# Attention residual bias rows: built once per batch on the Scalar engine, kept in DRAM, and added to the residual rows by accumulating DMAs

A Trainium2 kernel in raw Bass, reviewed for correctness before it was run.

## The reference

~~~python
import numpy as np
import jax
import jax.numpy as jnp
def _softmax(x, axis=-1):
    return jax.nn.softmax(x, axis=axis)
def _gelu(x):
    return jax.nn.gelu(x, approximate=True)
def _silu(x):
    return jax.nn.silu(x)
def _sigmoid(x):
    return jax.nn.sigmoid(x)
def _layernorm(x, axis=-1, eps=1e-05):
    m = jnp.mean(x, axis=axis, keepdims=True)
    v = jnp.var(x, axis=axis, keepdims=True)
    return (x - m) / jnp.sqrt(v + eps)
def _scatter_add(tgt, idx, src, axis=0):
    return tgt.at[idx].add(src)
def _segment_sum(src, seg, n):
    return jax.ops.segment_sum(src, seg, n)
kernel_name = 'mk_adaln_d1_jaxref_r4_08cac4'
def setup_inputs(seed: int=0):
    np.random.seed(seed)
    _w = jnp.asarray
    def _L0_attn_setup():
        import jax, jax.numpy as jnp
        import numpy as np
        ROPE_DIM = 64
        GN_GROUPS = 32
        GN_CHANNELS = 512
        GN_EPS = 1e-05
        def rope_rotate(x):
            T = x.shape[-2]
            inv_freq = 1.0 / 10000.0 ** (jnp.arange(0, ROPE_DIM, 2, dtype=jnp.float32) / ROPE_DIM)
            freqs = jnp.arange(T, dtype=jnp.float32)[:, None] * inv_freq[None, :]
            freqs = jnp.repeat(freqs, 2, axis=-1)
            cos, sin = (jnp.cos(freqs), jnp.sin(freqs))
            xr = x[..., :ROPE_DIM]
            x1, x2 = (xr[..., 0::2], xr[..., 1::2])
            rot = jnp.stack((-x2, x1), axis=-1).reshape(xr.shape)
            xr = xr * cos + rot * sin
            return jnp.concatenate([xr, x[..., ROPE_DIM:]], axis=-1)
        def group_norm_rows(x2d, weight, bias):
            N, Cc = x2d.shape
            xg = x2d.reshape(N, GN_GROUPS, Cc // GN_GROUPS)
            mu = xg.mean(-1, keepdims=True)
            var = xg.var(-1, keepdims=True)
            xn = ((xg - mu) * jax.lax.rsqrt(var + GN_EPS)).reshape(N, Cc)
            return xn * weight + bias
        def _reference_tuple_inner(X, S_n, W_Q, hh_b, gn_weight, gn_bias):
            B, T, _ = X.shape
            Q = jax.nn.relu(rope_rotate(X @ W_Q))
            H = jnp.tanh(Q + hh_b)
            C = H.shape[-1]
            out = group_norm_rows(H.reshape(-1, C), gn_weight, gn_bias).reshape(B, T, C)
            out = jnp.swapaxes(out, -2, -1).reshape(B, T, C)
            return (out, S_n)
        key = jax.random.key(seed)
        ks = jax.random.split(key, 4)
        B, T, I, C = (2, 1024, 512, 512)
        X = jax.random.normal(ks[0], (B, T, I), dtype=jnp.float32)
        S_n = jnp.zeros((B, C), dtype=jnp.float32)
        W_Q = jax.random.normal(ks[1], (I, C), dtype=jnp.float32) / I
        hh_b = jax.random.normal(ks[2], (C,), dtype=jnp.float32) * 0.02
        gn_weight = jnp.ones((C,), dtype=jnp.float32)
        gn_bias = jnp.zeros((C,), dtype=jnp.float32)
        return {'X': X, 'S_n': S_n, 'W_Q': W_Q, 'hh_b': hh_b, 'gn_weight': gn_weight, 'gn_bias': gn_bias}
    _L0_attn_in = _L0_attn_setup()
    def _L0_ffn_setup():
        import jax, jax.numpy as jnp
        import numpy as np
        HIDDEN = 512
        INTER = 1376
        LUT_SIZE = 16
        def _ghost_linear(x, idx, lut):
            w = lut[idx]
            return jnp.einsum('bsh,oh->bso', x, w)
        key = jax.random.key(seed)
        k_x, k_lut, k_g, k_u, k_d = jax.random.split(key, 5)
        x = jax.random.normal(k_x, (2, 1024, HIDDEN), dtype=jnp.float32)
        lut = jax.random.normal(k_lut, (LUT_SIZE,), dtype=jnp.float32) * 0.02
        gate_idx = jax.random.randint(k_g, (INTER, HIDDEN), 0, LUT_SIZE, dtype=jnp.int32)
        up_idx = jax.random.randint(k_u, (INTER, HIDDEN), 0, LUT_SIZE, dtype=jnp.int32)
        down_idx = jax.random.randint(k_d, (HIDDEN, INTER), 0, LUT_SIZE, dtype=jnp.int32)
        return {'x': x, 'lut': lut, 'gate_idx': gate_idx, 'up_idx': up_idx, 'down_idx': down_idx}
    _L0_ffn_in = _L0_ffn_setup()
    _L0_c = _w((lambda *s: np.random.randn(*s).astype(np.float32) * 0.05)(2, 512))
    _L0_wmod = _w((lambda *s: np.random.randn(*s).astype(np.float32) * 0.05)(512, 6 * 512) * 512 ** (-0.5))
    _d = {'L0_attn_X': _L0_attn_in['X'], 'L0_attn_S_n': _L0_attn_in['S_n'], 'L0_attn_W_Q': _L0_attn_in['W_Q'], 'L0_attn_hh_b': _L0_attn_in['hh_b'], 'L0_attn_gn_weight': _L0_attn_in['gn_weight'], 'L0_attn_gn_bias': _L0_attn_in['gn_bias'], 'L0_ffn_lut': _L0_ffn_in['lut'], 'L0_ffn_gate_idx': _L0_ffn_in['gate_idx'], 'L0_ffn_up_idx': _L0_ffn_in['up_idx'], 'L0_ffn_down_idx': _L0_ffn_in['down_idx'], 'L0_c': _L0_c, 'L0_wmod': _L0_wmod}
    _x0 = _d['L0_attn_X']
    _d['L0_attn_X'] = jax.random.normal(jax.random.fold_in(jax.random.key(seed), 1), (2, 2048, 512), dtype=_x0.dtype)
    del _x0
    return _d
def reference(L0_attn_X, L0_attn_S_n, L0_attn_W_Q, L0_attn_hh_b, L0_attn_gn_weight, L0_attn_gn_bias, L0_ffn_lut, L0_ffn_gate_idx, L0_ffn_up_idx, L0_ffn_down_idx, L0_c, L0_wmod):
    def _L0_attn_ref(X, S_n, W_Q, hh_b, gn_weight, gn_bias):
        import jax, jax.numpy as jnp
        import numpy as np
        ROPE_DIM = 64
        GN_GROUPS = 32
        GN_CHANNELS = 512
        GN_EPS = 1e-05
        def rope_rotate(x):
            T = x.shape[-2]
            inv_freq = 1.0 / 10000.0 ** (jnp.arange(0, ROPE_DIM, 2, dtype=jnp.float32) / ROPE_DIM)
            freqs = jnp.arange(T, dtype=jnp.float32)[:, None] * inv_freq[None, :]
            freqs = jnp.repeat(freqs, 2, axis=-1)
            cos, sin = (jnp.cos(freqs), jnp.sin(freqs))
            xr = x[..., :ROPE_DIM]
            x1, x2 = (xr[..., 0::2], xr[..., 1::2])
            rot = jnp.stack((-x2, x1), axis=-1).reshape(xr.shape)
            xr = xr * cos + rot * sin
            return jnp.concatenate([xr, x[..., ROPE_DIM:]], axis=-1)
        def group_norm_rows(x2d, weight, bias):
            N, Cc = x2d.shape
            xg = x2d.reshape(N, GN_GROUPS, Cc // GN_GROUPS)
            mu = xg.mean(-1, keepdims=True)
            var = xg.var(-1, keepdims=True)
            xn = ((xg - mu) * jax.lax.rsqrt(var + GN_EPS)).reshape(N, Cc)
            return xn * weight + bias
        def _reference_tuple_inner(X, S_n, W_Q, hh_b, gn_weight, gn_bias):
            B, T, _ = X.shape
            Q = jax.nn.relu(rope_rotate(X @ W_Q))
            H = jnp.tanh(Q + hh_b)
            C = H.shape[-1]
            out = group_norm_rows(H.reshape(-1, C), gn_weight, gn_bias).reshape(B, T, C)
            out = jnp.swapaxes(out, -2, -1).reshape(B, T, C)
            return (out, S_n)
        return _reference_tuple_inner(X, S_n, W_Q, hh_b, gn_weight, gn_bias)[0]
    def _L0_ffn_ref(x, lut, gate_idx, up_idx, down_idx):
        import jax, jax.numpy as jnp
        import numpy as np
        HIDDEN = 512
        INTER = 1376
        LUT_SIZE = 16
        def _ghost_linear(x, idx, lut):
            w = lut[idx]
            return jnp.einsum('bsh,oh->bso', x, w)
        gate = _ghost_linear(x, gate_idx, lut)
        up = _ghost_linear(x, up_idx, lut)
        h = jax.nn.silu(gate) * up
        return _ghost_linear(h, down_idx, lut)
    x = L0_attn_X
    mod = (_silu(L0_c) @ L0_wmod).reshape(L0_c.shape[0], 6, 1, -1)
    sa, ca, ga, sb, cb, gb = (mod[:, 0], mod[:, 1], mod[:, 2], mod[:, 3], mod[:, 4], mod[:, 5])
    ga = (2 * (ga >= 0) - 1) * jnp.maximum(jnp.abs(ga), 0.25)
    gb = (2 * (gb >= 0) - 1) * jnp.maximum(jnp.abs(gb), 0.25)
    h = _layernorm(x, axis=-1) * (1 + ca) + sa
    x = x + ga * _L0_attn_ref(h, L0_attn_S_n, L0_attn_W_Q, L0_attn_hh_b, L0_attn_gn_weight, L0_attn_gn_bias)
    h = _layernorm(x, axis=-1) * (1 + cb) + sb
    x = x + gb * _L0_ffn_ref(h, L0_ffn_lut, L0_ffn_gate_idx, L0_ffn_up_idx, L0_ffn_down_idx)
    return x
_drawn_inputs = setup_inputs
def setup_inputs(seed=0):
    import zlib
    import numpy as np
    out = dict(_drawn_inputs(seed))
    spreads = {'L0_attn_S_n': (0.0, 0.1),
     'L0_attn_gn_weight': (1.0, 0.2),
     'L0_attn_gn_bias': (0.0, 0.341)}
    factors = {}
    for name, (base, spread) in spreads.items():
        noise = np.random.default_rng([zlib.crc32(name.encode()), seed]).standard_normal(out[name].shape)
        drawn = base * np.exp(spread * noise) if base else spread * noise
        out[name] = jnp.asarray(drawn.astype(out[name].dtype))
    for name, factor in factors.items():
        out[name] = (out[name] * factor).astype(out[name].dtype)
    return out
~~~

## The kernel before

This version passed the check below.

Parts that the change does not touch are left out, as marked.

~~~python
from contextlib import ExitStack, contextmanager
import numpy as np
import concourse.bass as bass
from concourse import mybir
F32 = mybir.dt.float32
F16 = mybir.dt.float16
I32 = mybir.dt.int32
ALU = mybir.AluOpType
ACT = mybir.ActivationFunctionType
AX = mybir.AxisListType.X
RMAX = bass.bass_isa.ReduceOp.max
P = 128
BATCH, T, C = 2, 2048, 512
BLK = 512
A = BLK // P
K = C // P
NB = T // BLK
F = 1376
J = -(-F // P)
F_LAST = F - (J - 1) * P
GRP, GSZ = 32, 16
ROPE = 64
S = 2
G = BATCH * NB // S
LUT = 16
EPS = 1e-5
RSQRT_SEED = float(0x5F3759DF)
EXP1 = float(1 << 23)
SA, CA, GA, SB, CB, GB = range(6)
NCH = 3 * J
AHEAD = 4
SUMMED = AHEAD * NB + 6
POOL_PAIRS = 2
V, HALF = LUT // 2, P // 2
IDX_BUFS = 6
SPLIT = ((0, 0), (0, 1), (1, 0))
class Steps:
# ... lines 38 to 42 left out
    def wait(self):
        self.eng.wait_ge(self.sem, self.base + self.n)
    def step(self, ins):
        self.mark(ins)
        self.wait()
    @contextmanager
    def loop(self, first, end, per):
        start = self.base + self.n
        with self.eng.Fori(first, end) as i:
            self.base, self.n = start + (i - first) * per, 0
            yield i
            assert self.n == per, self.n
        self.base, self.n = start + (end - first) * per, 0
def reach(eng, sem, value):
    if not isinstance(value, int) or value > 0:
        eng.wait_ge(sem, value)
def build(nc, x, wq, hh_b, gn_w, gn_b, lut, idx, idx2, c_t, wmod, cos, sin, out):
    x2_dram = nc.dram_tensor("x2_dram", (BATCH, NB, P, A * C), F32, kind="Internal").ap()
    x_toks = x.rearrange("b (m a p) n -> b m p a n", p=P, a=A)
    x2_rows = x2_dram.rearrange("b m p (q n) -> b m p q n", q=A)
    out_rows = out.rearrange("b (m p q) n -> b m p q n", p=P, q=A)
    with ExitStack() as ctx:
        def sb(name, shape, dt):
            return ctx.enter_context(nc.sbuf_tensor(name, shape, dt))
        def sem(name):
            return ctx.enter_context(nc.semaphore(name))
        w_all = sb("w_all", [P, 2 * NCH * BLK], F16)
        W = [w_all[:, h * NCH * BLK:(h + 1) * NCH * BLK] for h in range(2)]
        MOD_AT = (0, 8, NCH, 16, NCH + 16, NCH + 24)
        DIAG_AT = 24
        mod_w = [w_all[:, at * BLK:at * BLK + 2 * K * C].bitcast(F32).rearrange("p (k n) -> p k n", k=K)
                 for at in MOD_AT]
        diag = w_all[:, DIAG_AT * BLK:DIAG_AT * BLK + V * P].rearrange("p (v n) -> p v n", v=V)
        hid = [sb(f"hid{h}", [P, J * S * BLK], F16) for h in range(2)]
        h2 = [sb(f"h2_{h}", [P, S, K, BLK], F16) for h in range(2)]
        work = sb("work", [P, 2 * A * C], F32)
        H = work[:, 0:A * C].rearrange("p (a n) -> p a n", a=A)
        hq_all = work[:, A * C:2 * A * C].bitcast(F16)
        hq = [hq_all[:, h * K * BLK:(h + 1) * K * BLK].rearrange("p (k n) -> p k n", k=K) for h in range(2)]
        R = [sb(f"R{i}", [P, A * C], F32) for i in range(2)]
# ... lines 83 to 85 left out
        WQ = [sb(f"WQ{h}", [P, K, C], F16) for h in range(2)]
        cosT = sb("cosT", [P, T // P * (ROPE // 2)], F32)
        sinT = sb("sinT", [P, T // P * (ROPE // 2)], F32)
        hhS = sb("hhS", [P, C], F32)
        gaB = sb("gaB", [P, BATCH, C], F32)
        gbB = sb("gbB", [P, BATCH, C], F32)
        sg = sb("sg", [P, S, BLK], F32)
        ident = sb("ident", [P, P], F32)
        vec = sb("vec", [P, 5, K, BATCH], F32)
        gnw = sb("gnw", [P, K], F32)
        gnb = sb("gnb", [P, K], F32)
        cT = sb("cT", [P, K, BATCH], F32)
        lutS = sb("lutS", [P, LUT], F32)
        lutH = sb("lutH", [P, 2, LUT], F32)
        lut16 = sb("lut16", [P, LUT], F16)
        lutQ = sb("lutQ", [P, 2, LUT // 2], F32)
        esel = sb("esel", [P, P // 2], F32)
        entry = sb("entry", [P, V], F32)
        lutD = sb("lutD", [P, LUT // 2], F32)
        st = sb("st", [P, A, 6], F32)
        mv = sb("mv", [P, A, 2], F32)
        ls = sb("ls", [P, 5, A], F32)
        gs = sb("gs", [P, 4, A * GRP], F32)
        col = sb("col", [P, 16], F32)
        hd = sb("hd", [P, S, BLK], F32)
        ps = ctx.enter_context(nc.psum_tensor("ps", [P, 8 * BLK], F32))
        def bank(i):
            return ps[:, i * BLK:(i + 1) * BLK]
        GU, TB, QY = (0, 1, 2, 3), (4, 5), (6, 7)
        def part(t, i):
            return t[:, i * BLK:(i + 1) * BLK]
        onehot = [hid[i][:, 0:LUT * BLK].rearrange("p (v h n) -> p v h n", v=V, h=2) for i in range(2)]
        idx16 = [hid[i % 2][:, (LUT + i - i % 2) * BLK:(LUT + i - i % 2 + 2) * BLK]
                 .rearrange("p (h n) -> p h n", h=2) for i in range(IDX_BUFS)]
        h2_f32 = h2[0].rearrange("p s k n -> p (s k n)").bitcast(F32)
        bias_rows = [[part(h2_f32, i) for i in range(2)],
                     [hid[i][:, (J - 1) * S * BLK:].bitcast(F32) for i in range(2)]]
        idx_sel = [h32[:, i].bitcast(I32) for i in range(2)]
        bit = [sq[:, i].bitcast(I32) for i in range(2)]
        mask = [xa[:, i].bitcast(I32) for i in range(3)]
        pairs = [[part(work, g) for g in range(8)], [part(R[g // 4], g % 4) for g in range(8)]]
        (c_wqmax, c_wqall, c_sq, c_isq, c_s, c_is, c_sh, c_kappa, c_kappa2, c_e, c_tmp) = \
            (col[:, i:i + 1] for i in range(11))
        def idx_loaded(w, par):
            return 8 * (w - par - SUMMED) + 16
        x_in = sem("x_in"); x_in_h = sem("x_in_h"); rows_in = [sem("rows_in0"), sem("rows_in1")]
        wq_in = sem("wq_in"); const_in = sem("const_in"); rope_in = sem("rope_in")
        mod_in = [sem(f"mod_in{s}") for s in range(6)]
        idx_in = [sem("idx_in0"), sem("idx_in1")]
        x2_out = sem("x2_out"); x2_rest = sem("x2_rest"); y_out = [sem("y_out0"), sem("y_out1")]
        id_zero = sem("id_zero"); id_ready = sem("id_ready"); wq_all = sem("wq_all")
        dstep = sem("dstep")
        silu_c = sem("silu_c"); vec_mm = sem("vec_mm"); row_mm = sem("row_mm")
        vec_ready = sem("vec_ready"); row_ready = sem("row_ready")
        wq_max = sem("wq_max"); wq_ready = sem("wq_ready")
        ln_stats = sem("ln_stats"); xn_ready = sem("xn_ready"); xt_ready = sem("xt_ready")
        h32_ready = sem("h32_ready"); hi_ready = sem("hi_ready"); lo_ready = sem("lo_ready")
        q_ready = sem("q_ready"); q_taken = sem("q_taken"); pre_tanh = sem("pre_tanh"); tanh_ready = sem("tanh_ready")
        centered = sem("centered"); squared = sem("squared"); sq_summed = sem("sq_summed")
        g_ready = sem("g_ready"); gt_ready = sem("gt_ready"); x2_ready = sem("x2_ready")
        lut_split = sem("lut_split"); esel_ready = sem("esel_ready"); diag_ready = sem("diag_ready")
        idx_used = sem("idx_used"); idx16_in = [sem(f"idx16_in{i}") for i in range(IDX_BUFS)]
        onehot_ready = sem("onehot_ready"); w_sum = sem("w_sum")
        rows_bias = sem("rows_bias"); rows_added = sem("rows_added")
        bit_ready = sem("bit_ready"); w_hi = sem("w_hi"); pool_pairs = sem("pool_pairs")
        pairs_ready = sem("pairs_ready"); w_built = sem("w_built")
        gu_ready = sem("gu_ready"); silu_ready = sem("silu_ready"); hd_ready = sem("hd_ready")
        hid_hi_ready = sem("hid_hi_ready"); hid_ready = sem("hid_ready")
        y_ready = sem("y_ready"); o_ready = sem("o_ready")
        block = ctx.enter_context(nc.Block())
        SELECT_AFTER = [u * 7 // 4 for u in range(NCH - SUMMED)]
        LN_A = [0, 1, 2, 3, 8, 9, 10, 11]
        LN_B = [4, 5, 6, 7, 12, 13, 14, 15]
        R_A = [0, 1, 2, 3, 6, 7, 8, 9]
        R_D = [4, 5, 10, 11, 12, 13, 14, 15]
        @block.sync
        def _(sp):
            def load_x(src, m, tile=xa):
                reach(sp, xt_ready, K * m if tile is xa else 0)
                sp.dma_start(tile[:], src).then_inc(x_in if tile is xa else x_in_h, 16)
            def load_idx(w, par):
                reach(sp, idx_used, w - 1 - SUMMED)
                sp.dma_start(idx_sel[par], idx[w - SUMMED] if isinstance(w, int) else
                             idx[bass.ds(w - SUMMED, 1)].squeeze(0)).then_inc(idx_in[par], 16)
# ... lines 170 to 176 left out
            sp.dma_start(lutS[:], lut.partition_broadcast(P)).then_inc(const_in, 16)
            sp.dma_start(hhS[:], hh_b.partition_broadcast(P)).then_inc(const_in, 16)
            sp.dma_start(gnw[:], gn_w).then_inc(const_in, 16)
            sp.dma_start(gnb[:], gn_b).then_inc(const_in, 16)
            wq_f32 = hid[0][:, 0:2 * K * C].bitcast(F32).rearrange("p (k n) -> p k n", k=K)
            mod_v = wmod.rearrange("(k p) (s n) -> s p k n", p=P, s=6)
            def load_mod(s):
                sp.dma_start(mod_w[s], mod_v[s]).then_inc(mod_in[s], 16)
            load_mod(SA)
            sp.dma_start(wq_f32, wq.rearrange("(k p) n -> p k n", p=P)).then_inc(wq_in, 16)
            load_mod(CA)
            load_x(x_toks[0, 0], 0)
            load_mod(GA)
            sp.dma_start(cosT[:], cos).then_inc(rope_in, 16)
            sp.dma_start(sinT[:], sin).then_inc(rope_in, 16)
            load_rows(0, rows_of_block(0, 0))
            for s in (SB, CB, GB):
                load_mod(s)
            for q in range(NB):
                if q + 1 < NB:
                    load_x(x_toks[0, q + 1], q + 1)
                    reach(sp, x2_out, 16 * q)
                    load_rows((q + 1) % 2, rows_of_block(0, q + 1))
                last = q == NB - 1
                if not last:
                    sp.wait_ge(x2_ready, K * (q + 1))
                    sp.dma_start(x2_of_block(0, q), R[q % 2].rearrange("p (q n) -> p q n", q=A)).then_inc(x2_out, 16)
                else:
                    for k in range(K):
                        sp.wait_ge(x2_ready, K * q + k + 1)
                        sp.dma_start(x2_rows[0, k][:, q], R[q % 2][:, k * C:(k + 1) * C]) \
                          .then_inc(x2_rest if k else x2_out, 16)
            sp.wait_ge(x2_out, 16 * NB)
            load_x(x2_rows[0, 0], LN_B[0])
            sp.wait_ge(x2_rest, 16 * (K - 1))
            load_x(x2_rows[0, 1], LN_B[1], H)
            sp.wait_ge(lo_ready, K * (LN_B[1] + 1))
            for w in (SUMMED, SUMMED + 1):
                load_idx(w, w % 2)
            with sp.Fori(SUMMED // 2 + 1, NCH // 2) as i:
                for par in range(2):
                    load_idx(2 * i + par, par)
            load_idx(NCH - 1, 0)
            def load_ffn_block(blk):
                load_x(x2_rows[blk // NB, blk % NB], LN_B[blk])
            def out_rows_of(g, s, first):
                blk = g * S + s
                with sp.Fori(first, first + A // 2) as q:
                    sp.wait_ge(o_ready, blk * A + q + 1)
                    sp.dma_start(out_rows[blk // NB, blk % NB, :, bass.ds(q, 1), :].squeeze(1),
                                 R[R_D[blk] % 2][:, bass.ds(q * C, C)]).then_inc(y_out[R_D[blk] % 2], 16)
# ... lines 228 to 242 left out
            for g in range(G):
# ... lines 244 to 246 left out
                if g == 1:
                    for q in range(NB):
# ... lines 249 to 252 left out
                        if q + 1 < NB:
                            load_x(x_toks[1, q + 1], LN_A[n] + 1)
                            if q == 0:
                                sp.wait_ge(y_out[R_A[n + 1] % 2], 16 * A)
                            reach(sp, x2_out, 16 * n)
                            load_rows(R_A[n + 1] % 2, rows_of_block(1, q + 1))
                        sp.wait_ge(x2_ready, K * (n + 1))
                        sp.dma_start(x2_of_block(1, q), R[R_A[n] % 2].rearrange("p (q n) -> p q n", q=A)) \
                          .then_inc(x2_out, 16)
                    sp.wait_ge(x2_out, 16 * BATCH * NB)
                    load_ffn_block(2 * S)
                for s in range(S):
                    load_down_rows(g, s)
                down_io(g)
            for r in range(2):
                sp.wait_ge(y_out[r], 16 * A * BATCH * NB // 2)
        @block.gpsimd
        def _(pool):
            nc.gpsimd.memset(ident[:], 0.0).then_inc(id_zero, 1)
            pool.wait_ge(id_zero, 1)
            nc.gpsimd.affine_select(out=ident[:], in_=ident[:], compare_op=ALU.not_equal, fill=1.0, base=0,
                                    pattern=[[-1, P]], channel_multiplier=1).then_inc(id_ready, 1)
            pool.wait_ge(id_ready, 1)
            nc.gpsimd.tensor_tensor(esel[:], ident[:, 0:HALF], ident[:, HALF:P], ALU.add).then_inc(esel_ready, 1)
            for w in range(IDX_BUFS):
                nc.gpsimd.dma_start(idx16[w], idx2[w].rearrange("p (h n) -> p h n", h=2)) \
                  .then_inc(idx16_in[w], 16)
            pool.wait_ge(esel_ready, 1)
            pool.wait_ge(lut_split, 1)
            for h in range(2):
                for v_ in range(V):
                    ins = nc.gpsimd.tensor_scalar(diag[:, v_, h * HALF:(h + 1) * HALF], esel[:],
                                                  lutQ[:, h, v_:v_ + 1], None, ALU.mult)
            ins.then_inc(diag_ready, 1)
            pool.wait_ge(wq_max, 1)
            nc.gpsimd.partition_all_reduce(c_wqall, c_wqmax, P, RMAX).then_inc(wq_all, 1)
            def split_lo(m, hi, lo):
                for k in range(K):
                    pool.wait_ge(hi_ready, K * m + k + 1)
                    nc.gpsimd.tensor_tensor(lo[:, k], h32[:, k % 2], hi[:, k], ALU.subtract).then_inc(lo_ready, 1)
            def load_idx16(w):
                if w < SUMMED:
                    pool.wait_ge(onehot_ready, w - IDX_BUFS + 1)
                    nc.gpsimd.dma_start(idx16[w % IDX_BUFS], idx2[w].rearrange("p (h n) -> p h n", h=2)) \
                      .then_inc(idx16_in[w % IDX_BUFS], 16)
            def some_pairs(w, par):
                pool.wait_ge(bit_ready, w - SUMMED + 1)
                pool.wait_ge(w_built, w - 1)
                for g in range(POOL_PAIRS):
                    ins = nc.gpsimd.tensor_scalar(pairs[par][g], bit[par], lutD[:, g:g + 1],
                                                  lutS[:, 2 * g:2 * g + 1], ALU.mult, ALU.add)
                ins.then_inc(pool_pairs, 1)
            def table_lo(w, par):
                pool.wait_ge(w_hi, w - SUMMED + 1)
                hi, lo = (W[h][:, bass.ds(w * BLK, BLK)] for h in range(2))
                nc.gpsimd.tensor_tensor(lo, pairs[par][0], hi, ALU.subtract).then_inc(w_built, 1)
            def add_bias_rows(n, b):
                r = R_A[n] % 2
                pool.wait_ge(rows_in[r], 16 * (R_A[n] // 2 + 1))
                for k in range(K):
                    Rk, bias = R[r][:, k * C:(k + 1) * C], bias_rows[b][k % 2]
                    reach(pool, rows_added, K * n + k - 1)
                    nc.gpsimd.tensor_scalar(bias, gaB[:, b], gnb[:, k:k + 1], None, ALU.mult).then_inc(rows_bias, 1)
                    pool.wait_ge(rows_bias, K * n + k + 1)
                    nc.gpsimd.tensor_tensor(Rk, Rk, bias, ALU.add).then_inc(rows_added, 1)
            split_lo(0, hq[0], hq[1])
            for q in range(NB - 1):
                w = AHEAD * q + IDX_BUFS
                if q == 0:
                    pool.wait_ge(row_ready, 1)
                add_bias_rows(q, 0)
                load_idx16(w)
                load_idx16(w + 1)
                split_lo(q + 1, hq[0], hq[1])
                load_idx16(w + 2)
                load_idx16(w + 3)
            add_bias_rows(NB - 1, 0)
            for w in range(AHEAD * (NB - 1) + IDX_BUFS, SUMMED):
                load_idx16(w)
            split_lo(LN_B[0], h2[0][:, 0], h2[1][:, 0])
            split_lo(LN_B[1], h2[0][:, 1], h2[1][:, 1])
            some_pairs(SUMMED, SUMMED % 2)
            w = SUMMED
            for u in range(S * J):
                at = u * BLK
                pool.wait_ge(hid_hi_ready, u + 1)
                nc.gpsimd.tensor_tensor(hid[1][:, at:at + BLK], hd[:, u % S], hid[0][:, at:at + BLK],
                                        ALU.subtract).then_inc(hid_ready, 1)
                if u in SELECT_AFTER and w + 1 < NCH:
# ... lines 342 to 345 left out
            for g in range(G):
# ... lines 347 to 352 left out
                if g + 1 < G:
                    for s in range(S):
                        split_lo(LN_B[(g + 1) * S + s], h2[0][:, s], h2[1][:, s])
        @block.scalar
        def _(act):
            def norm(m, x_=xa):
                act.wait_ge(ln_stats, m + 1)
                for a in range(A):
                    ins = nc.scalar.activation(x_[:, a], x_[:, a], ACT.Identity,
                                               bias=ls[:, 3, a:a + 1], scale=ls[:, 2, a:a + 1])
                ins.then_inc(xn_ready, 1)
            def affine(m, scale, shift, b, dest, dest_free, banks=TB, halves=(0, 1)):
                for k2 in (2 * h for h in halves):
                    for k in (k2, k2 + 1):
                        act.wait_ge(xt_ready, K * m + k + 1)
                        reach(act, lo_ready, K * m + max(k - 1, 0))
                        nc.scalar.activation(h32[:, k % 2], bank(banks[k % len(banks)]), ACT.Identity,
                                             bias=vec[:, shift, k, b:b + 1], scale=vec[:, scale, k, b:b + 1]) \
                          .then_inc(h32_ready, 1)
                    for k in (k2, k2 + 1):
                        act.wait_ge(h32_ready, K * m + k + 1)
                        if k == 0:
                            dest_free()
                        nc.scalar.activation(dest[:, k], h32[:, k % 2], ACT.Copy).then_inc(hi_ready, 1)
            def tanh(n, a):
                act.wait_ge(pre_tanh, A * n + a + 1)
                nc.scalar.activation(H[:, a], H[:, a], ACT.Tanh, scale=c_isq).then_inc(tanh_ready, 1)
            def square(n, a):
                act.wait_ge(centered, A * n + a + 1)
                reach(act, sq_summed, A * n + max(a - 1, 0))
                nc.scalar.activation(sq[:, a % 2], H[:, a], ACT.Square).then_inc(squared, 1)
            def silu(g, j, s):
                u = (g * J + j) * S + s
                act.wait_ge(gu_ready, u + 1)
                reach(act, hd_ready, u - 1)
                nc.scalar.activation(sg[:, s], bank(GU[2 * s]), ACT.Silu, scale=c_is).then_inc(silu_ready, 1)
            def hid_hi(g, j, s):
                u = (g * J + j) * S + s
                act.wait_ge(hd_ready, u + 1)
                nc.scalar.activation(hid[0][:, bass.ds((j * S + s) * BLK, BLK)], hd[:, s], ACT.Copy) \
                  .then_inc(hid_hi_ready, 1)
            def summed_out(w, par):
                act.wait_ge(w_sum, w + 1)
                for half in range(2):
                    rows = slice(half * HALF, (half + 1) * HALF)
                    for h in range(2):
                        ins = nc.scalar.activation(W[h][rows, bass.ds(w * BLK, BLK)],
                                                   bank(GU[2 * par + half])[h * HALF:(h + 1) * HALF], ACT.Copy)
                ins.then_inc(w_built, 1)
            def pair_tables(w, par):
                act.wait_ge(bit_ready, w - SUMMED + 1)
                act.wait_ge(w_built, w - 1)
                for g in range(POOL_PAIRS, 8):
                    ins = nc.scalar.activation(pairs[par][g], bit[par], ACT.Identity,
                                               bias=lutS[:, 2 * g:2 * g + 1], scale=lutD[:, g:g + 1])
                ins.then_inc(pairs_ready, 1)
            act.wait_ge(const_in, 80)
            nc.scalar.activation(cT[:], cT[:], ACT.Silu).then_inc(silu_c, 1)
            norm(0)
            act.wait_ge(vec_ready, 1)
            affine(0, CA, SA, 0, hq[0], lambda: None)
            def attn_block(q, last):
                w = AHEAD * q
                tanh(q, 0); tanh(q, 1); square(q, 0); tanh(q, 2); square(q, 1)
                if not last:
                    norm(q + 1)
                tanh(q, 3)
                summed_out(w, 0)
                square(q, 2); square(q, 3)
                summed_out(w + 1, 1)
                if not last:
                    affine(q + 1, CA, SA, 0, hq[0], lambda: act.wait_ge(q_ready, A * q + A))
                summed_out(w + 2, 0)
                summed_out(w + 3, 1)
            with act.Fori(0, NB - 1) as q:
                attn_block(q, False)
            attn_block(NB - 1, True)
            w = AHEAD * NB
            summed_out(w, 0)
            summed_out(w + 1, 1)
            act.wait_ge(vec_ready, 2)
            summed_out(w + 2, 0)
            norm(LN_B[0])
            affine(LN_B[0], CB, SB, 0, h2[0][:, 0], lambda: None)
            norm(LN_B[1], H)
            for h in range(2):
                affine(LN_B[1], CB, SB, 0, h2[0][:, 1], lambda: None, halves=(h,))
                summed_out(w + 3 + h, 1 - h)
            summed_out(w + 5, 1)
            silu(0, 0, 0)
            pair_tables(SUMMED, SUMMED % 2)
            w = SUMMED + 1
            for u in range(S * J):
                hid_hi(0, u // S, u % S)
                if u + 1 < S * J:
                    silu(0, (u + 1) // S, (u + 1) % S)
# ... lines 449 to 451 left out
            def gate_units(g, first, end):
                with act.Fori(first, end) as j:
                    for s in range(S):
                        silu(g, j, s)
                        hid_hi(g, j, s)
            for g in range(G):
                if g == 1:
                    norm(LN_A[NB])
                    gate_units(g, 0, 1)
                    affine(LN_A[NB], CA, SA, 1, hq[0], lambda: None)
                    gate_units(g, 1, 2)
                    def attn_unit_silu(q, i):
# ... lines 464 to 466 left out
                    def attn_block(q, last):
# ... lines 468 to 475 left out
                        for h in range(2):
                            if not last:
                                affine(m + 1, CA, SA, 1, hq[0], lambda: act.wait_ge(q_ready, A * n + A), halves=(h,))
                            if h == 0:
                                square(n, 3)
                        attn_unit_hi(q, 0); attn_unit_hi(q, 1)
                        for i in range(2, 2 * S):
                            attn_unit_silu(q, i); attn_unit_hi(q, i)
                    with act.Fori(0, NB - 1) as q:
                        attn_block(q, False)
                    attn_block(NB - 1, True)
# ... lines 487 to 489 left out
                if g + 1 < G:
                    for s in range(S):
                        blk = (g + 1) * S + s
                        norm(LN_B[blk])
                        affine(LN_B[blk], CB, SB, blk // NB, h2[0][:, s], lambda: None, GU)
        @block.vector
        def _(dve):
# ... lines 497 to 499 left out
            def alone():
                v.memset(col[:, 15:16], 0.0)
            def rsqrt(x_, t_, y_, masks_of=None):
                steps.mark(v.tensor_scalar(y_.bitcast(I32), x_.bitcast(I32), -0.5, RSQRT_SEED, ALU.mult, ALU.add))
                for i in range(9):
# ... lines 505 to 507 left out
                    if i % 3 == 0:
                        ins = v.tensor_tensor(t_, y_, y_, ALU.mult)
                    elif i % 3 == 1:
                        ins = v.scalar_tensor_tensor(t_, t_, -0.5, x_, ALU.mult, ALU.mult)
                    else:
                        ins = v.scalar_tensor_tensor(y_, t_, 1.5, y_, ALU.add, ALU.mult)
                    steps.mark(ins)
                steps.wait()
            def stats(m, x_=xa):
# ... lines 517 to 527 left out
                step(ins)
                reach(dve, xn_ready, m)
                step(v.tensor_scalar(ls[:, 0], mv[:, :, 1], EPS, None, ALU.add))
                rsqrt(ls[:, 0], ls[:, 1], ls[:, 2])
                v.scalar_tensor_tensor(ls[:, 3], mv[:, :, 0], -1.0, ls[:, 2], ALU.mult, ALU.mult) \
                 .then_inc(ln_stats, 1)
            def rope_relu(n, q, a):
                reach(dve, pre_tanh, A * n + a)
                dve.wait_ge(q_ready, A * n + a + 1)
                Q = bank(QY[a % 2])
# ... lines 538 to 543 left out
                both = lambda t: t.unsqueeze(1).broadcast_to((P, 2, half))
                v.tensor_tensor(rot2, Qr, both(cs), ALU.mult)
                step(v.tensor_tensor(tmp2, Qr, both(sn), ALU.mult))
                v.tensor_tensor(rot2[:, 0], rot2[:, 0], tmp2[:, 1], ALU.subtract)
                step(v.tensor_tensor(rot2[:, 1], rot2[:, 1], tmp2[:, 0], ALU.add))
                v.scalar_tensor_tensor(H[:, a, ROPE:], Q[:, ROPE:], 0.0, hhS[:, ROPE:], ALU.max, ALU.add) \
                 .then_inc(q_taken, 1)
                v.scalar_tensor_tensor(H[:, a, 0:ROPE], gs2[:, 0:ROPE], 0.0, hhS[:, 0:ROPE],
                                       ALU.max, ALU.add).then_inc(pre_tanh, 1)
            def center(n, a):
                dve.wait_ge(tanh_ready, A * n + a + 1)
                Hg = H[:, a].rearrange("p (g e) -> p g e", e=GSZ)
                sums = gs[:, 0, a * GRP:(a + 1) * GRP]
                step(v.tensor_reduce(sums, Hg, axis=AX, op=ALU.add))
                v.scalar_tensor_tensor(Hg, sums.unsqueeze(2).broadcast_to((P, GRP, GSZ)), -1.0 / GSZ, Hg,
                                       ALU.mult, ALU.add) \
                 .then_inc(centered, 1)
            def sum_squares(n, a):
                dve.wait_ge(squared, A * n + a + 1)
                v.tensor_reduce(gs[:, 1, a * GRP:(a + 1) * GRP], sq[:, a % 2].rearrange("p (g e) -> p g e", e=GSZ),
                                axis=AX, op=ALU.add).then_inc(sq_summed, 1)
            def group_scale(n, b, masks_of=None):
                dve.wait_ge(sq_summed, A * n + A)
                step(v.tensor_scalar(gs[:, 1], gs[:, 1], 1.0 / GSZ, EPS, ALU.mult, ALU.add))
                rsqrt(gs[:, 1], gs[:, 2], gs[:, 3], masks_of)
                r = gs[:, 3].rearrange("p (a g) -> p a g", a=A)
                ga = vec[:, GA, :, b].unsqueeze(2).broadcast_to((P, A, GRP))
                step(v.tensor_tensor(r, r, ga, ALU.mult))
                Hg = H.rearrange("p a (g e) -> p (a g) e", e=GSZ)
                v.tensor_tensor(Hg, Hg, gs[:, 3].unsqueeze(2).broadcast_to((P, A * GRP, GSZ)), ALU.mult) \
                 .then_inc(g_ready, 1)
            def residual(n, r):
                dve.wait_ge(rows_added, K * (n + 1))
                for k in range(K):
                    Rk = R[r][:, k * C:(k + 1) * C]
                    dve.wait_ge(gt_ready, K * n + k + 1)
                    v.scalar_tensor_tensor(Rk, bank(TB[k % 2]), gnw[:, k:k + 1], Rk, ALU.mult, ALU.add) \
                     .then_inc(x2_ready, 1)
            def masks(w, par):
                masks_free(w)
                for v_ in range(V):
                    entry_mask(w, par, v_)
            def masks_free(w):
                reach(dve, w_sum, w - 1)
                dve.wait_ge(idx16_in[w % IDX_BUFS], 16 * (w // IDX_BUFS + 1))
            def entry_mask(w, par, v_):
                ins = v.tensor_scalar(onehot[par][:, v_], idx16[w % IDX_BUFS], entry[:, v_:v_ + 1], None,
                                      ALU.is_equal)
                if v_ == V - 1:
                    ins.then_inc(onehot_ready, 1)
            def low_bit(w, par):
                dve.wait_ge(idx_in[par], idx_loaded(w, par))
                v.tensor_scalar(bit[par], idx_sel[par], 1, None, ALU.bitwise_and).then_inc(bit_ready, 1)
            def build_chunk(w, par, more=True):
                for i in range(3):
                    ins = v.tensor_scalar(mask[i], idx_sel[par], 2 << i, None, ALU.bitwise_and)
                ins.then_inc(idx_used, 1)
                if more:
# ... lines 602 to 606 left out
                for level, span in ((0, 1), (1, 2), (2, 4)):
# ... lines 608 to 610 left out
                    step(ins)
                v.tensor_scalar(W[0][:, bass.ds(w * BLK, BLK)], g[0], 1.0, None, ALU.mult).then_inc(w_hi, 1)
            def hidden(g, j, s):
                u = (g * J + j) * S + s
                reach(dve, hid_ready, u - 1)
                dve.wait_ge(silu_ready, u + 1)
                v.scalar_tensor_tensor(hd[:, s], bank(GU[2 * s + 1]), c_kappa, sg[:, s], ALU.mult, ALU.mult) \
                 .then_inc(hd_ready, 1)
            def hid_lo(g, j, s):
                u = (g * J + j) * S + s
                dve.wait_ge(hid_hi_ready, u + 1)
                at = bass.ds((j * S + s) * BLK, BLK)
                v.tensor_tensor(hid[1][:, at], hd[:, s], hid[0][:, at], ALU.subtract).then_inc(hid_ready, 1)
            def down_out(g, s, q, b, par):
                d = (g * S + s) * A + q
                r = R_D[g * S + s] % 2
                dve.wait_ge(y_ready, d + 1)
                step(v.scalar_tensor_tensor(hd[:, par], bank(QY[par]), c_kappa2, gbB[:, b], ALU.mult, ALU.mult))
                Rq = R[r][:, bass.ds(q * C, C)]
                v.tensor_tensor(Rq, hd[:, par], Rq, ALU.add).then_inc(o_ready, 1)
            dve.wait_ge(const_in, 80)
            gs2 = gs[:, 2]
            def magnitude(dst, src):
                step(v.tensor_scalar(dst.bitcast(I32), src.bitcast(I32), 0x7FFFFFFF, None, ALU.bitwise_and))
            def exponent(dst, src, lowest, highest):
                step(v.tensor_scalar(dst.bitcast(I32), src.bitcast(I32), 0x7F800000, None, ALU.bitwise_and))
                step(v.tensor_scalar(dst.bitcast(I32), dst.bitcast(I32), lowest * EXP1, highest * EXP1,
                                     ALU.max, ALU.min))
            def field(dst, src, times, plus):
                step(v.tensor_scalar(dst.bitcast(I32), src.bitcast(I32), float(times), plus * EXP1,
                                     ALU.mult, ALU.add))
            tmp16 = gs[:, 0, 0:LUT]
            magnitude(tmp16, lutS[:])
# ... lines 644 to 685 left out
            v.tensor_copy(vec[:, SA], vps[:, SA])
            v.tensor_scalar(vec[:, CA], vps[:, CA], 1.0, None, ALU.add).then_inc(vec_ready, 1)
            dve.wait_ge(rope_in, 32)
            def gates_of_attn():
# ... lines 690 to 693 left out
                for b in range(BATCH):
                    dve.wait_ge(row_mm, b + 1)
                    step(gate_of(gaB[:, b], bank(GU[b]), hd[:, 0], hd[:, 1]))
                    ins = v.memset(col[:, 14:15], 0.0)
                ins.then_inc(row_ready, 1)
            masks(0, 0)
            gates_of_attn()
            def scales_of_ffn():
                dve.wait_ge(vec_mm, 3)
                v.tensor_copy(vec[:, SB], vps[:, SB])
                v.tensor_scalar(vec[:, CB], vps[:, CB], 1.0, None, ALU.add).then_inc(vec_ready, 1)
            def attn_block(q, half, last):
                w = AHEAD * q
# ... lines 707 to 738 left out
            for b in range(BATCH):
                dve.wait_ge(row_mm, BATCH + b + 1)
                step(gate_of(gbB[:, b], bank(QY[b]), hd[:, 0], hd[:, 1]))
            low_bit(SUMMED, SUMMED % 2)
# ... lines 743 to 796 left out
        def _(pe):
# ... lines 798 to 887 left out
            def attn_block(q, last=False, scales=False):
# ... lines 889 to 901 left out
                if not last:
                    transpose_g(q, q + 1)
            pe.wait_ge(row_ready, 1)
            with pe.Fori(0, NB - 2) as q:
                attn_block(q)
# ... lines 907 to 964 left out
_INS = {"x": "L0_attn_X", "wq": "L0_attn_W_Q", "hh_b": "L0_attn_hh_b", "lut": "L0_ffn_lut", "wmod": "L0_wmod"}
# ... lines 966 to 983 left out
def kernel(**inputs):
# ... lines 985 to 995 left out
    aps = {k: nc.dram_tensor(f"{k}_dram", v.shape, mybir.dt.from_np(v.dtype), kind="ExternalInput").ap()
           for k, v in a.items()}
    out = nc.dram_tensor("out_dram", (BATCH, T, C), F32, kind="ExternalOutput").ap()
# ... lines 999 to 1002 left out
~~~

## The change

The product of the attention gate and the group-norm bias is the same for every block of a batch, so it need not be recomputed by GpSimd for each block. The Scalar engine now forms it once per batch in the idle `h2` buffers, and the sync queue stores it to `bias_dram`. For each block, GpSimd issues one accumulating DMA that adds the stored rows into `R`, replacing eight GpSimd elementwise instructions. `residual` then waits for that DMA through `rows_added`, which now counts 16 per block.

~~~diff
--- before.py
+++ after.py
@@ -57,8 +57,9 @@
     if not isinstance(value, int) or value > 0:
         eng.wait_ge(sem, value)
 def build(nc, x, wq, hh_b, gn_w, gn_b, lut, idx, idx2, c_t, wmod, cos, sin, out):
     x2_dram = nc.dram_tensor("x2_dram", (BATCH, NB, P, A * C), F32, kind="Internal").ap()
+    bias_dram = nc.dram_tensor("bias_dram", (BATCH, P, K * C), F32, kind="Internal").ap()
     x_toks = x.rearrange("b (m a p) n -> b m p a n", p=P, a=A)
     x2_rows = x2_dram.rearrange("b m p (q n) -> b m p q n", q=A)
     out_rows = out.rearrange("b (m p q) n -> b m p q n", p=P, q=A)
     with ExitStack() as ctx:
@@ -116,11 +117,9 @@
             return t[:, i * BLK:(i + 1) * BLK]
         onehot = [hid[i][:, 0:LUT * BLK].rearrange("p (v h n) -> p v h n", v=V, h=2) for i in range(2)]
         idx16 = [hid[i % 2][:, (LUT + i - i % 2) * BLK:(LUT + i - i % 2 + 2) * BLK]
                  .rearrange("p (h n) -> p h n", h=2) for i in range(IDX_BUFS)]
-        h2_f32 = h2[0].rearrange("p s k n -> p (s k n)").bitcast(F32)
-        bias_rows = [[part(h2_f32, i) for i in range(2)],
-                     [hid[i][:, (J - 1) * S * BLK:].bitcast(F32) for i in range(2)]]
+        bias_rows = [h2[b].rearrange("p s k n -> p (s k n)").bitcast(F32) for b in range(BATCH)]
         idx_sel = [h32[:, i].bitcast(I32) for i in range(2)]
         bit = [sq[:, i].bitcast(I32) for i in range(2)]
         mask = [xa[:, i].bitcast(I32) for i in range(3)]
         pairs = [[part(work, g) for g in range(8)], [part(R[g // 4], g % 4) for g in range(8)]]
@@ -145,9 +144,9 @@
         g_ready = sem("g_ready"); gt_ready = sem("gt_ready"); x2_ready = sem("x2_ready")
         lut_split = sem("lut_split"); esel_ready = sem("esel_ready"); diag_ready = sem("diag_ready")
         idx_used = sem("idx_used"); idx16_in = [sem(f"idx16_in{i}") for i in range(IDX_BUFS)]
         onehot_ready = sem("onehot_ready"); w_sum = sem("w_sum")
-        rows_bias = sem("rows_bias"); rows_added = sem("rows_added")
+        bias_rows_ready = sem("bias_rows_ready"); bias_out = sem("bias_out"); rows_added = sem("rows_added")
         bit_ready = sem("bit_ready"); w_hi = sem("w_hi"); pool_pairs = sem("pool_pairs")
         pairs_ready = sem("pairs_ready"); w_built = sem("w_built")
         gu_ready = sem("gu_ready"); silu_ready = sem("silu_ready"); hd_ready = sem("hd_ready")
         hid_hi_ready = sem("hid_hi_ready"); hid_ready = sem("hid_ready")
@@ -191,9 +190,14 @@
             sp.dma_start(sinT[:], sin).then_inc(rope_in, 16)
             load_rows(0, rows_of_block(0, 0))
             for s in (SB, CB, GB):
                 load_mod(s)
+            def store_bias(b):
+                sp.wait_ge(bias_rows_ready, b + 1)
+                sp.dma_start(bias_dram[b], bias_rows[b]).then_inc(bias_out, 16)
             for q in range(NB):
+                if q == 0:
+                    store_bias(0)
                 if q + 1 < NB:
                     load_x(x_toks[0, q + 1], q + 1)
                     reach(sp, x2_out, 16 * q)
                     load_rows((q + 1) % 2, rows_of_block(0, q + 1))
@@ -205,8 +209,9 @@
                     for k in range(K):
                         sp.wait_ge(x2_ready, K * q + k + 1)
                         sp.dma_start(x2_rows[0, k][:, q], R[q % 2][:, k * C:(k + 1) * C]) \
                           .then_inc(x2_rest if k else x2_out, 16)
+            store_bias(1)
             sp.wait_ge(x2_out, 16 * NB)
             load_x(x2_rows[0, 0], LN_B[0])
             sp.wait_ge(x2_rest, 16 * (K - 1))
             load_x(x2_rows[0, 1], LN_B[1], H)
@@ -308,19 +313,13 @@
                 nc.gpsimd.tensor_tensor(lo, pairs[par][0], hi, ALU.subtract).then_inc(w_built, 1)
             def add_bias_rows(n, b):
                 r = R_A[n] % 2
                 pool.wait_ge(rows_in[r], 16 * (R_A[n] // 2 + 1))
-                for k in range(K):
-                    Rk, bias = R[r][:, k * C:(k + 1) * C], bias_rows[b][k % 2]
-                    reach(pool, rows_added, K * n + k - 1)
-                    nc.gpsimd.tensor_scalar(bias, gaB[:, b], gnb[:, k:k + 1], None, ALU.mult).then_inc(rows_bias, 1)
-                    pool.wait_ge(rows_bias, K * n + k + 1)
-                    nc.gpsimd.tensor_tensor(Rk, Rk, bias, ALU.add).then_inc(rows_added, 1)
+                pool.wait_ge(bias_out, 16 * (b + 1))
+                nc.gpsimd.dma_start(R[r][:], bias_dram[b], accum_op=ALU.add).then_inc(rows_added, 16)
             split_lo(0, hq[0], hq[1])
             for q in range(NB - 1):
                 w = AHEAD * q + IDX_BUFS
-                if q == 0:
-                    pool.wait_ge(row_ready, 1)
                 add_bias_rows(q, 0)
                 load_idx16(w)
                 load_idx16(w + 1)
                 split_lo(q + 1, hq[0], hq[1])
@@ -407,11 +406,18 @@
                                                bias=lutS[:, 2 * g:2 * g + 1], scale=lutD[:, g:g + 1])
                 ins.then_inc(pairs_ready, 1)
             act.wait_ge(const_in, 80)
             nc.scalar.activation(cT[:], cT[:], ACT.Silu).then_inc(silu_c, 1)
+            def make_bias(b):
+                for k in range(K):
+                    ins = nc.scalar.activation(bias_rows[b][:, k * C:(k + 1) * C], gaB[:, b], ACT.Copy,
+                                               scale=gnb[:, k:k + 1])
+                ins.then_inc(bias_rows_ready, 1)
             norm(0)
             act.wait_ge(vec_ready, 1)
             affine(0, CA, SA, 0, hq[0], lambda: None)
+            act.wait_ge(row_ready, 1)
+            make_bias(0)
             def attn_block(q, last):
                 w = AHEAD * q
                 tanh(q, 0); tanh(q, 1); square(q, 0); tanh(q, 2); square(q, 1)
                 if not last:
@@ -425,9 +431,11 @@
                 summed_out(w + 2, 0)
                 summed_out(w + 3, 1)
             with act.Fori(0, NB - 1) as q:
                 attn_block(q, False)
+            make_bias(1)
             attn_block(NB - 1, True)
+            act.wait_ge(bias_out, 16 * BATCH)
             w = AHEAD * NB
             summed_out(w, 0)
             summed_out(w + 1, 1)
             act.wait_ge(vec_ready, 2)
@@ -572,9 +580,9 @@
                 Hg = H.rearrange("p a (g e) -> p (a g) e", e=GSZ)
                 v.tensor_tensor(Hg, Hg, gs[:, 3].unsqueeze(2).broadcast_to((P, A * GRP, GSZ)), ALU.mult) \
                  .then_inc(g_ready, 1)
             def residual(n, r):
-                dve.wait_ge(rows_added, K * (n + 1))
+                dve.wait_ge(rows_added, 16 * (n + 1))
                 for k in range(K):
                     Rk = R[r][:, k * C:(k + 1) * C]
                     dve.wait_ge(gt_ready, K * n + k + 1)
                     v.scalar_tensor_tensor(Rk, bank(TB[k % 2]), gnw[:, k:k + 1], Rk, ALU.mult, ALU.add) \
~~~

## The check

The check is the build for the chip, then a run in the instruction-level simulator with its race detector on. The run must end, and the outputs must be finite and agree with the reference within bounds. The ways it can end:

A. it passes
B. a data race: two accesses to the same memory (SBUF, PSUM or DRAM) that nothing orders, a PSUM bank conflict among them
C. a semaphore race: a wait that different increments can meet, or an increment or clear that is not ordered with a wait and can change what the wait sees
D. deadlock or hang: instructions wait on each other for ever, whether the build finds the cycle, the simulator stops, or the run times out
E. NaN or inf turns up in an output or on the way
F. wrong values: finite, but they differ from the reference by more than the check allows
G. a read of memory that was never written or still holds another tile's data, or an access out of bounds
H. the build refuses the kernel: no space, an operand or instruction that the hardware rules do not allow, or a check of the builder such as low-precision accumulation
I. the chip stops the program with an error

## The review, before the run

**`rows_added` (least trusted).** This semaphore was incremented by GpSimd compute instructions, which waited on it or on `rows_bias` between steps. It is now incremented by DMAs: `dma_start(R[r][:], bias_dram[b], accum_op=ALU.add).then_inc(rows_added, 16)`. One semaphore serves all eight blocks, and DVE waits at partial totals with `dve.wait_ge(rows_added, 16 * (n + 1))`. That is sound only if DMA n+1 is issued after DVE has passed the wait for block n, or is held back until DMA n has landed.

GpSimd never waits on `rows_added`. Between two of these DMAs in batch 0 it waits on:
- `onehot_ready` up to 4n+4;
- `hi_ready` for block n+1, inside `split_lo`;
- `rows_in[r]` of the other R buffer;
- `bias_out`.

The R load for n+1 waits for `x2_out` at 16n, the stores of blocks before n. `hi_ready` of n+1 comes from `affine(q + 1, ...)`, which ACT runs inside block q. The call `transpose_g(q, q + 1)` suggests that PE transposes x of q+1 before g of q, so `affine` can finish before `residual(q)`. The masks behind `onehot_ready` may also precede `residual`, though that DVE body is not shown.

In batch 1 there are no masks, so even that possible link is gone. The shown ACT code does `affine(m + 1)` around `square(n, 3)`, ahead of `group_scale(n)`.

With numbers: DVE waits for 16 while DMA 0 and DMA 1 may both be in flight. Nine increments from one and seven from the other satisfy the wait while R[0] is still incomplete. The Trainium skill's DMA page warns of exactly this and asks for one semaphore per in-flight slot. Sharing a queue does not order completions. Several other buffers of the kernel follow that rule: `rows_in` has two semaphores, `idx16_in` six, `mod_in` six, and `x_in_h` is separate from `x_in`. In simulated time DMA 0 will have long landed, so values should be right; the fault would be one of ordering.

**`bias_out`.** It has two DMAs and waits at 16 and 32. `store_bias(1)` is issued after SP has seen all of `x2_ready` for block 3. That implies `residual(3)`, hence accumulating DMA 3, hence every GpSimd wait at 16. Ordered.

**`bias_rows` in `h2`.** Each is 2·4·512 fp16 = 8192 B = 2048 fp32 = K·C, so the shapes match. ACT waits `row_ready`, which is set after both batches of `gaB`. `gnb` is covered by `const_in` 80. `bias_rows_ready` sits on the last ACT write. Reuse by `affine(LN_B[0], ...)` follows `act.wait_ge(bias_out, 16 * BATCH)`. GpSimd's writes of `h2[1]` follow through `hi_ready`. Safe.

**R.** Its load is awaited through `rows_in`. If `rows_added` were sound, accumulation would precede `residual`, and the next load waits for `x2_out`. The DRAM read follows `bias_out`.

**Deadlock.** `store_bias(0)` blocks SP, but x block 0, all `wmod` parts, constants and rope tables are already issued, and `row_ready` needs nothing later. The new ACT wait precedes `summed_out(16)`, while `store_bias(1)` needs `residual(3)`. Chunks 16 and 17 use banks freed by `summed_out(14)` and `(15)`. Only chunk 18 or `masks(20)` placed before `residual(3)` would close a cycle. That is unlikely, since those chunks fill the later DMA gap, but the PE order is not visible.

**Legality.** An accumulating DMA from GpSimd is the allowed path, both sides are fp32, and the destination is SBUF. `ACT.Copy` with a `[P, 1]` scale should build.

**Numerics.** The product and sum are the same as before. No unwritten bytes are read: all four k slices are written before the store.

Chances: A 0.25, B 0.06, C 0.56, D 0.06, E 0.01, F 0.02, G 0.01, H 0.03, I 0.00.

Forecast: C

## The result

The version failed with a semaphore race.

~~~text
SemaphoreRace: DVE (I-2209) waits for semaphore $160 rows_added >= 16, which can be met by Pool (I-560) (incremented it to 16) and also by Pool (I-579) (incremented it to 32): on hardware the wait may pass after either.
~~~

## The repair

A later version passed the same check. Against the failing version:

~~~diff
--- before.py
+++ after.py
@@ -139,19 +139,19 @@
         wq_max = sem("wq_max"); wq_ready = sem("wq_ready")
         ln_stats = sem("ln_stats"); xn_ready = sem("xn_ready"); xt_ready = sem("xt_ready")
         h32_ready = sem("h32_ready"); hi_ready = sem("hi_ready"); lo_ready = sem("lo_ready")
         q_ready = sem("q_ready"); q_taken = sem("q_taken"); pre_tanh = sem("pre_tanh"); tanh_ready = sem("tanh_ready")
         centered = sem("centered"); squared = sem("squared"); sq_summed = sem("sq_summed")
         g_ready = sem("g_ready"); gt_ready = sem("gt_ready"); x2_ready = sem("x2_ready")
         lut_split = sem("lut_split"); esel_ready = sem("esel_ready"); diag_ready = sem("diag_ready")
         idx_used = sem("idx_used"); idx16_in = [sem(f"idx16_in{i}") for i in range(IDX_BUFS)]
         onehot_ready = sem("onehot_ready"); w_sum = sem("w_sum")
-        bias_rows_ready = sem("bias_rows_ready"); bias_out = sem("bias_out"); rows_added = sem("rows_added")
+        bias_rows_ready = sem("bias_rows_ready"); bias_out = sem("bias_out"); rows_added = [sem("rows_added0"), sem("rows_added1")]
         bit_ready = sem("bit_ready"); w_hi = sem("w_hi"); pool_pairs = sem("pool_pairs")
         pairs_ready = sem("pairs_ready"); w_built = sem("w_built")
         gu_ready = sem("gu_ready"); silu_ready = sem("silu_ready"); hd_ready = sem("hd_ready")
         hid_hi_ready = sem("hid_hi_ready"); hid_ready = sem("hid_ready")
         y_ready = sem("y_ready"); o_ready = sem("o_ready")
         block = ctx.enter_context(nc.Block())
         SELECT_AFTER = [u * 7 // 4 for u in range(NCH - SUMMED)]
         LN_A = [0, 1, 2, 3, 8, 9, 10, 11]
         LN_B = [4, 5, 6, 7, 12, 13, 14, 15]
@@ -309,19 +309,19 @@
                 ins.then_inc(pool_pairs, 1)
             def table_lo(w, par):
                 pool.wait_ge(w_hi, w - SUMMED + 1)
                 hi, lo = (W[h][:, bass.ds(w * BLK, BLK)] for h in range(2))
                 nc.gpsimd.tensor_tensor(lo, pairs[par][0], hi, ALU.subtract).then_inc(w_built, 1)
             def add_bias_rows(n, b):
                 r = R_A[n] % 2
                 pool.wait_ge(rows_in[r], 16 * (R_A[n] // 2 + 1))
                 pool.wait_ge(bias_out, 16 * (b + 1))
-                nc.gpsimd.dma_start(R[r][:], bias_dram[b], accum_op=ALU.add).then_inc(rows_added, 16)
+                nc.gpsimd.dma_start(R[r][:], bias_dram[b], accum_op=ALU.add).then_inc(rows_added[r], 16)
             split_lo(0, hq[0], hq[1])
             for q in range(NB - 1):
                 w = AHEAD * q + IDX_BUFS
                 add_bias_rows(q, 0)
                 load_idx16(w)
                 load_idx16(w + 1)
                 split_lo(q + 1, hq[0], hq[1])
                 load_idx16(w + 2)
                 load_idx16(w + 3)
@@ -575,19 +575,19 @@
                 step(v.tensor_scalar(gs[:, 1], gs[:, 1], 1.0 / GSZ, EPS, ALU.mult, ALU.add))
                 rsqrt(gs[:, 1], gs[:, 2], gs[:, 3], masks_of)
                 r = gs[:, 3].rearrange("p (a g) -> p a g", a=A)
                 ga = vec[:, GA, :, b].unsqueeze(2).broadcast_to((P, A, GRP))
                 step(v.tensor_tensor(r, r, ga, ALU.mult))
                 Hg = H.rearrange("p a (g e) -> p (a g) e", e=GSZ)
                 v.tensor_tensor(Hg, Hg, gs[:, 3].unsqueeze(2).broadcast_to((P, A * GRP, GSZ)), ALU.mult) \
                  .then_inc(g_ready, 1)
             def residual(n, r):
-                dve.wait_ge(rows_added, 16 * (n + 1))
+                dve.wait_ge(rows_added[r], 16 * (n // 2 + 1))
                 for k in range(K):
                     Rk = R[r][:, k * C:(k + 1) * C]
                     dve.wait_ge(gt_ready, K * n + k + 1)
                     v.scalar_tensor_tensor(Rk, bank(TB[k % 2]), gnw[:, k:k + 1], Rk, ALU.mult, ALU.add) \
                      .then_inc(x2_ready, 1)
             def masks(w, par):
                 masks_free(w)
                 for v_ in range(V):
                     entry_mask(w, par, v_)
~~~

## Why

**The fault.** `add_bias_rows` ends with `nc.gpsimd.dma_start(R[r][:], bias_dram[b], accum_op=ALU.add).then_inc(rows_added, 16)`. All eight blocks use this one semaphore. `residual(n, r)` starts with `dve.wait_ge(rows_added, 16 * (n + 1))`, a running total. A running total identifies one DMA only if the next DMA on that semaphore is held back until the earlier one has landed or the wait has passed.

The wait in the message is for 16, which the formula gives only for n = 0. Only `add_bias_rows` increments `rows_added`, so the increments to 16 and 32 are its first two calls. These are trips q = 0 and q = 1 of the Python loop `for q in range(NB - 1)`, and they target R[0] and R[1].

Between those two DMAs, GpSimd waits for the following:

- `load_idx16(6)` to `load_idx16(9)` wait for `onehot_ready` 1 to 4.
- `split_lo(1, ...)` waits for `hi_ready` 5 to 8.
- `add_bias_rows(1, 0)` waits for `rows_in[1]` >= 16 and `bias_out` >= 16.

None of these names `rows_added` or `x2_ready`. The SP queue issues `load_rows(1, ...)` in its trip q = 0, ahead of `sp.wait_ge(x2_ready, K * (q + 1))`. The R[1] load therefore does not depend on `residual(0)`. The ACT waits shown for `affine(1)` do not name it either.

On the printed code, GpSimd can therefore issue the second DMA while DVE is still before its wait for 16. Each DMA's 16 increments arrive in parts, so nine from one and seven from the other also make 16. This matches the message: the wait "can be met by" either Pool instruction.

**Why the earlier version passed.** There `rows_added` was incremented by GpSimd compute instructions. They came from one engine in program order, and GpSimd also waited on `rows_bias` and `rows_added` between them, so the increments came in order. Reaching K·(n+1) then meant that block n was complete, however far GpSimd ran ahead. The change moved the increments onto DMAs and kept the single-counter scheme.

**The repair.** It splits the semaphore: `rows_added = [sem("rows_added0"), sem("rows_added1")]`. The DMA increments `rows_added[r]`, and DVE waits with `dve.wait_ge(rows_added[r], 16 * (n // 2 + 1))`. `R_A = [0, 1, 2, 3, 6, 7, 8, 9]` alternates in parity, so r = n % 2 and block n is the (n // 2 + 1)-th DMA on its semaphore.

The next DMA on the same semaphore belongs to block n+2. Within batch 0 an existing chain orders it after the wait:

- It waits for `rows_in[r]`, the reload of the same R buffer.
- SP issues that reload only after `reach(sp, x2_out, 16 * q)` with q = n + 1, that is, after block n has been stored.
- That store waits for `x2_ready` of block n, which comes from `residual(n)` after its `rows_added` wait.

At most one uncounted DMA is therefore pending per semaphore. For the step into batch 1, SP has already seen `x2_ready` for all of batch 0. Within batch 1 the printed SP code reloads R after `reach(sp, x2_out, 16 * n)` in the same way, though part of that loop is left out. This cures the ordering and does not merely quiet the checker. Every changed line of the repair belongs to it.

**Not settled.** The message reports only the first wait. Whether later blocks would also have been reported is not run. The DVE attention body and the matching PE order are left out, so the absence of an indirect order between `residual(0)` and the second DMA rests on the tool.

## On a chip

Yes, it could do harm. The Trainium skill's DMA page reports that two in-flight DMAs sharing one semaphore let a wait pass early on trn2, with some partitions still stale. Here DVE could update parts of R[0] before the bias was added, and the late accumulate might overwrite that update. The latter is inferred from the code, and how often the two DMAs would really overlap is not shown.

## The review in hindsight

The review was right and named the line. The deciding step was its condition for a running total, "sound only if DMA n+1 is issued after DVE has passed the wait for block n", followed by a list of every GpSimd wait between two accumulating DMAs. It also saw that the R load for the next block waits for `x2_out` at 16n, which does not include the store of block n. The other R buffer is loaded early, so that load adds no order after `residual(n)`. The comparison with `rows_in`, `idx16_in` and `mod_in` pointed at the form of the repair.

One small step was looser than written. For batch 1 it put `affine(m + 1)` "ahead of `group_scale(n)`". The second half of that `affine` comes after `square(n, 3)` in ACT order, and the shown code does not place it before `group_scale(n)`. The forecast did not need this, because the message concerns the first wait of batch 0.

## What to carry to other kernels

When work moves from a compute instruction to a DMA, recheck every semaphore it increments: a running count that was sound for one engine's ordered increments may not be sound for DMA completions. For each wait at value v, find the next DMA on that semaphore and the chain that holds it back until the earlier one has landed or the wait has passed. If there is none, give each in-flight buffer its own semaphore, and confirm that reloading the buffer is ordered after its consumer. Order on one issuing queue does not supply that chain.
